# A change to a kernel

A Trainium2 kernel in raw Bass. Each change is traced through the code before it is run; then its result is given, and at the end why.

## The inputs

From the reference program:

~~~python
kernel_name = 'mk_flamingo_gated_d1_seqx_r4_a90fb8'
~~~

The reference program's inputs, by name, type and shape:

~~~text
x: float32 [2, 1024, 256]
ctx_1024: float32 [2, 77, 256]
g_xattn: float32 [1]
g_ffn: float32 [1]
L0_xattn_Wq: float32 [256, 256]
L0_xattn_bq: float32 [256]
L0_xattn_Wk: float32 [256, 256]
L0_xattn_bk: float32 [256]
L0_xattn_Wv: float32 [256, 256]
L0_xattn_bv: float32 [256]
L0_xattn_Wo: float32 [256, 256]
L0_xattn_bo: float32 [256]
L0_ffn_Wg: float32 [256, 8]
L0_ffn_W1: float32 [8, 256, 512]
L0_ffn_W2: float32 [8, 256, 512]
L0_ffn_W3: float32 [8, 512, 256]
~~~

## The kernel

This version passes the check below. Parts that the changes do not touch are left out, as marked.

~~~python
from contextlib import ExitStack
import concourse.bass as bass
from concourse import mybir
P = 128
ALU = mybir.AluOpType
ACT = mybir.ActivationFunctionType
AX_X = mybir.AxisListType.X
F32 = mybir.dt.float32
BF16 = mybir.dt.bfloat16
I32 = mybir.dt.int32
U32 = mybir.dt.uint32
F32R = mybir.dt.float32r
def middle(t, low, high):
    return low <= t < high if isinstance(t, int) else True
def run_steps(eng, step, first, last):
    with eng.Fori(first // 2, last // 2) as i:
        for parity in range(2):
            step(i * 2 + parity, parity, i)
def flamingo_layer(nc, x, ctx, g_xattn, g_ffn, wq, bq, wk, bk, wv, bv, wo, bo, wg, w1, w2, w3, out):
    B, S, D = x.shape
    KEYS = ctx.shape[1]
    HD = 16
    HEADS = D // HD
    E, _, HID = w1.shape
    DK = D // P
    HK = HID // P
    T = B * S
    TT = T // P
    HEADS_HALF = P // HD
    FLAT = HEADS * KEYS
    PCH = -(-FLAT // P)
    VW = HD + 1
    BANK_HEADS = 6
    TOPK = 2
    SQ = 1.0 / float(HD) ** 0.5
    EPS = 1e-5
    META = 4
    ROW = D + META
    CAPACITY = T + P
    XS_ROWS = E * CAPACITY + P
    NT = T * TOPK // P + E - 1
    GROUPS = ((0, TT // 2), (TT // 2, TT))
    NG = len(GROUPS)
    NGT = max(b - a for a, b in GROUPS)
    READY = [-(-(b * P * TOPK - E * (P - 1)) // P) for _, b in GROUPS[:-1]] + [NT]
    COLS = max(b - a for a, b in zip([0] + READY, READY))
    LOOP_A = (6, 12)
    LOOP_E = ((NT - 1 - (NT - 1 - 10) // 2 * 2, NT - 1),)
    SCHEDULE = ([("A", t) for t in range(LOOP_A[0])] + [("loop A",) + LOOP_A, ("top", 0, 0), ("top", 0, 1), ("A", 12),
# ... lines 50 to 55 left out
    SPLIT = (2, 2 + 2 * E)
    PIECE = 512
    PIECES = 3 * DK * HID // PIECE
    AHEAD = list(SCHEDULE)
    AHEAD.remove(("A", TT + 2))
    AHEAD.insert(AHEAD.index(("A", TT + 1)) + 1, ("A", TT + 2))
    RANK_EXPERT_STEP = 2
    RANK_STEP = 12
    assert HID == PIECE and PIECES == 6 and HK * D == 2 * PIECE
    assert B == 2 and S % P == 0 and DK == 2 and HEADS == 16 and TT % 2 == 0 and NT % 2 == 1
    head0 = [c * P // KEYS for c in range(PCH)]
    heads_in = [min(c * P + P - 1, FLAT - 1) // KEYS - head0[c] + 1 for c in range(PCH)]
    SPAN = max(heads_in)
    xs = nc.dram_tensor("sorted_rows", (XS_ROWS, ROW), F32).ap()
    acc = nc.dram_tensor("accumulator", (T + P, D), F32).ap()
    vflat_dram = nc.dram_tensor("values_by_head", (B, PCH * P, VW), F32).ap()
    with ExitStack() as stack:
        def sb(name, shape, dt=F32):
            return stack.enter_context(nc.sbuf_tensor(name, shape, dt))
        def sem(name):
            return stack.enter_context(nc.semaphore(name))
        bank = [stack.enter_context(nc.psum_tensor(f"bank{i}", [P, 512], F32)) for i in range(6)]
        score_banks = stack.enter_context(nc.psum_tensor("score_banks", [P, 2, 512], F32))
        ident = sb("ident", [P, P])
        ones_f = sb("ones_f", [P, P])
        before_b = sb("before_b", [P, P], BF16)
        ones_b = sb("ones_b", [P, P], BF16)
        kmask = sb("kmask", [P, HEADS_HALF])
        vmask = sb("vmask", [P, PCH, SPAN])
        expert_step_c = sb("expert_step_c", [P, NG, E])
        desc = sb("desc", [P, E])
# ... lines 87 to 90 left out
        wqo_sb = sb("wqo_sb", [P, 2, DK, D])
        wq_sb, wo_sb = wqo_sb[:, 0, :, :], wqo_sb[:, 1, :, :]
        wg_sb = sb("wg_sb", [P, DK, E])
        bq_sb = sb("bq_sb", [P, DK])
        bk_sb = sb("bk_sb", [P, DK])
# ... lines 96 to 107 left out
        def setup_buffer(words, partitions=P):
            setup_at[0] -= words
            return low_area[0:partitions, setup_at[0]:setup_at[0] + words]
        ctx_sb = setup_buffer(B * D, KEYS).rearrange("p (b d) -> p b d", b=B)
        wk_sb, wv_sb = (setup_buffer(DK * D).rearrange("p (k n) -> p k n", k=DK) for _ in range(2))
        bv_sb = setup_buffer(D, KEYS)
        ctxT = setup_buffer(DK * B * KEYS).rearrange("p (k n) -> p k n", k=DK)
        kT = setup_buffer(DK * B * KEYS).rearrange("p (k n) -> p k n", k=DK)
        v_sb = setup_buffer(B * HEADS * VW, KEYS).rearrange("p (b h w) -> p b h w", b=B, h=HEADS)
        vflat = setup_buffer(B * PCH * VW).rearrange("p (b c w) -> p b c w", b=B, c=PCH)
        assert setup_at[0] >= 0
        kblock = low_area[:, (E - 1) * low_words:].rearrange("p (b m h k) -> p b m h k", b=B, m=DK, h=HEADS_HALF)
        vblock = sb("vblock", [P, B, PCH, SPAN, VW])
        rows = sb("rows", [P, TT, ROW])
        x_sb = x1 = rows[:, :, 0:D]
# ... lines 123 to 129 left out
        xn, o_sb = small_area[:, 0:D], small_area[:, D:2 * D]
        xnT, qT, oT = (small_area[:, a * D:(a + 1) * D].rearrange("p (k n) -> p k n", k=DK) for a in range(2, 5))
        negmax = sb("negmax", [P, 2, HEADS])
        probs = sb("probs", [P, PCH * P])
        shifted = probs[:, 0:FLAT]
        before = shifted[:, 0:P]
        st1 = shifted[:, P:P + 6 * TT].rearrange("p (t s) -> p t s", t=TT)
        desc_i, cap_base_i, tile_no_i, tile_128_i = (
            shifted[:, (2 + a) * P:(2 + a) * P + n].bitcast(I32) for a, n in enumerate((E, E, NT, TT)))
        probsT = sb("probsT", [P, PCH + DK, P])
        rden = sb("rden", [P, 2, HEADS])
        st2 = sb("st2", [P, 2, 6])
# ... lines 142 to 144 left out
        shift2 = sb("shift2", [P, 2])
        xg = sb("xg", [P, D])
        logits = sb("logits", [P, TT, E])
        best = [sb(f"best{c}", [P, NGT]) for c in range(TOPK)]
# ... lines 149 to 171 left out
        NV = NG * E
        past_area = probsT[:, :, :].rearrange("p c n -> p (c n)")[:, 2 * D:]
        weighted_area = low_area[:, E * low_words:]
        assert max(E * TT, COLS * NV) <= (PCH + DK) * P - 2 * D
        tile_expert = sb("tile_expert", [P, NT])
        tile_expert_i = sb("tile_expert_i", [P, NT], I32)
# ... lines 178 to 182 left out
        silu = wqo_sb[:, 0, :, :].rearrange("p k n -> p (k n)")
        h = probs[:, 2 * ROW:2 * ROW + HID]
        xt = probs[:, 0:2 * ROW].rearrange("p (a f) -> p a f", a=2)
        assert 2 * ROW + HID <= PCH * P
        y_sb = [probsT[:, c * DK:(c + 1) * DK, :].rearrange("p k n -> p (k n)") for c in range(2)]
        weight1 = sb("weight1", [P, 2])
        weight = sb("weight", [P, NT])
# ... lines 190 to 222 left out
        shifted_ready = sem("shifted_ready")
        probs_ready = sem("probs_ready")
        probsT_in_psum = sem("probsT_in_psum")
        probsT_ready = sem("probsT_ready")
        pv_in_psum = sem("pv_in_psum")
        rden_ready = sem("rden_ready")
        o_ready = sem("o_ready")
        oT_in_psum = sem("oT_in_psum")
        oT_ready = sem("oT_ready")
        attn_in_psum = sem("attn_in_psum")
        x1_ready = sem("x1_ready")
        st2_ready = sem("st2_ready")
# ... lines 235 to 239 left out
        acc_written = sem("acc_written")
        xg_ready = sem("xg_ready")
        logits_in_psum = sem("logits_in_psum")
        rstd2_ready = sem("rstd2_ready")
        rows_kept = sem("rows_kept")
        pv_bank_read = sem("pv_bank_read")
        stats1_ready = sem("stats1_ready")
        xn_scale_ready = sem("xn_scale_ready")
# ... lines 248 to 250 left out
        ranks_in_psum = sem("ranks_in_psum")
# ... lines 252 to 272 left out
        out_written = sem("out_written")
        bank_x, bank_o, bank_pv = bank[0], bank[1], bank[2]
        bank_p = [bank[3], bank[4]]
        scores_last = bank[5]
        logits_psum = bank_pv[:, HEADS * VW:HEADS * VW + E]
        ranks_psum = bank_pv[:, 512 - 2 * NGT * E:512].rearrange("p (a t e) -> p a t e", a=2, e=E)
        assert HEADS * VW + E <= 512 - 2 * NGT * E
        q_psum = bank_x[:, D:2 * D].rearrange("p (k n) -> p k n", k=DK)
        pv_psum = bank_pv[:, 0:HEADS * VW].rearrange("p (h w) -> p h w", h=HEADS)
        N_POOL_SETUP = [0]
        u_psum, v_psum = score_banks[:, 0, :], score_banks[:, 1, :]
        xT_psum, hT_psum, y_psum = scores_last[:, 0:D], bank_x[:, :], bank_o[:, 0:D]
        def bcast(ap, axis, n):
            shape = list(ap.shape)
            shape.insert(axis, n)
            return ap.unsqueeze(axis).to_broadcast(shape)
        def token_view(dram, b):
            return dram[b * S:(b + 1) * S, :].rearrange("(m p) d -> p m d", p=P)
        def tiles_of(tensor, b):
            return tensor[:, :, :].rearrange("p (m b) d -> p m b d", b=B)[:, :, b, :]
        def upper(ap):
            return ap.bitcast(BF16).rearrange("p (n two) -> p n two", two=2)[:, :, 1]
        def chunk_groups(t, g):
            if isinstance(t, int) and t > TT:
                return 3 * TT + t - TT
            return (t - 1) * 3 + g + 1
        block = stack.enter_context(nc.Block())
        @block.gpsimd
        def _(pool):
            def done(ins):
                N_POOL_SETUP[0] += 1
                ins.then_inc(pool_step, 1)
                pool.wait_ge(pool_step, N_POOL_SETUP[0])
            done(pool.memset(ones_f[:, :], 1.0))
            done(pool.affine_select(out=ident[:, :], in_=ones_f[:, :], compare_op=ALU.is_equal, fill=0.0,
                                    base=0, pattern=[[-1, P]], channel_multiplier=1))
            done(pool.affine_select(out=kmask[:, :], in_=ones_f[:, 0:HEADS_HALF], compare_op=ALU.is_ge, fill=0.0,
                                    base=0, pattern=[[-HD, HEADS_HALF]], channel_multiplier=1))
            done(pool.affine_select(out=kmask[:, :], in_=kmask[:, :], compare_op=ALU.is_ge, fill=0.0,
                                    base=HD - 1, pattern=[[HD, HEADS_HALF]], channel_multiplier=-1))
            for c in range(PCH):
                pool.affine_select(out=vmask[:, c, :], in_=ones_f[:, 0:SPAN], compare_op=ALU.is_ge, fill=0.0,
                                   base=c * P - KEYS * head0[c], pattern=[[-KEYS, SPAN]],
                                   channel_multiplier=1).then_inc(pool_step, 1)
            N_POOL_SETUP[0] += PCH
            pool.wait_ge(pool_step, N_POOL_SETUP[0])
            for c in range(PCH):
                pool.affine_select(out=vmask[:, c, :], in_=vmask[:, c, :], compare_op=ALU.is_ge, fill=0.0,
                                   base=KEYS * head0[c] + KEYS - 1 - c * P, pattern=[[KEYS, SPAN]],
                                   channel_multiplier=-1).then_inc(pool_step, 1)
            N_POOL_SETUP[0] += PCH
            pool.memset(probs[:, FLAT:PCH * P], 0.0).then_inc(pool_step, 1)
            pool.memset(scan_keep[:, :, :], 1.0).then_inc(pool_step, 1)
            pool.memset(expert_step_c[:, :, :], 1.0).then_inc(pool_step, 1)
# ... lines 327 to 348 left out
            def scale_x(t0, t1):
                var, std, shift = var1[:, t0:t1], rstd1[:, t0:t1], shift1[:, t0:t1]
                def scaled(ins):
                    scale_steps[0] += 1
                    ins.then_inc(xn_scale_ready, 1)
                    pool.wait_ge(xn_scale_ready, scale_steps[0])
                scaled(pool.tensor_tensor(var.unsqueeze(2), mv1[:, t0:t1, 1:2], eps[:, t0:t1].unsqueeze(2), ALU.add))
                scaled(pool.tensor_tensor(std, var, minus_half[:, t0:t1], ALU.pow))
                scaled(pool.tensor_tensor(shift.unsqueeze(2), mv1[:, t0:t1, 0:1], std.unsqueeze(2), ALU.mult))
                scaled(pool.tensor_scalar(shift, shift, -1.0, 0.0, ALU.mult, ALU.add))
            def normalise_x(t):
                if t >= 1:
                    pool.wait_ge(xnT_in_psum, t)
                pool.tensor_scalar(xn, x_sb[:, t, :], rstd1[:, t:t + 1], shift1[:, t:t + 1],
                                   ALU.mult, ALU.add).then_inc(xn_ready, 1)
            def residual(t):
                pool.tensor_tensor(x1[:, t, :], x_sb[:, t, :], bo_sb[:, :], ALU.add).then_inc(residual_ready, 1)
            def normalise_x1(t):
# ... lines 367 to 374 left out
                if t >= 1:
                    pool.wait_ge(probsT_in_psum, chunk_groups(t + 2, 2))
                pool.tensor_scalar(xg[:, :], x1[:, t, :], rstd2[:, p:p + 1], shift2[:, p:p + 1],
                                   ALU.mult, ALU.add).then_inc(xg_ready, 1)
            def keep_rows(t):
                p = t % 2
                pool.wait_ge(acc_written, 16 * (t + 1))
                pool.tensor_scalar(rows[:, t, 0:D], x1[:, t, :], rstd2[:, p:p + 1], shift2[:, p:p + 1],
                                   ALU.mult, ALU.add).then_inc(rows_kept, 1)
            def scatter(t):
                for c in range(TOPK):
                    pool.indirect_dma_start(
                        out=xs, out_offset=bass.IndirectOffsetOnAxis(ap=slot[c][:, t:t + 1].bitcast(U32), axis=0),
                        in_=rows[:, t, :], in_offset=None).then_inc(rows_scattered[0 if t < GROUPS[0][1] else 1], 16)
            def add_rows(j):
                pool.wait_ge(y_ready, j + 1)
                if j >= 1:
                    pool.wait_ge(y_added, j * 16)
                pool.indirect_dma_start(
                    out=acc, out_offset=bass.IndirectOffsetOnAxis(ap=ids[:, j:j + 1].bitcast(U32), axis=0),
                    in_=y_sb[j % 2], in_offset=None, compute_op=ALU.add).then_inc(y_added, 16)
            def load_high(e):
                if e >= 1:
                    pool.wait_ge(w_high_loaded, 16 * 3 * e)
                for w, at in ((w1[e], 0), (w2[e], 2), (w3[e], 4)):
                    pool.dma_start(wh_sb[:, e, at:at + 2, :].rearrange("p c n -> p (c n)").rearrange(
                        "p (k n) -> p k n", n=w.shape[1]), w.rearrange("(k p) n -> p k n", p=P)).then_inc(w_high_loaded, 16)
            def split_low(t):
                e, at = (t - SPLIT[0]) // 2, t % 2 * 3 + 2
                pool.wait_ge(w_high_loaded, 16 * 3 * (e + 1))
                pool.wait_ge(w_piece_loaded[2], (t - SPLIT[0] + 1) * 16)
                pool.tensor_tensor(wl_sb[:, e, at, :], w_piece[:, 2, :], wh_sb[:, e, at, :].bitcast(F32),
                                   ALU.subtract).then_inc(w_low_ready[2], 1)
# ... lines 408 to 420 left out
            for what, *at in AHEAD:
# ... lines 422 to 429 left out
                for t in steps:
                    if what in ("A", "loop A"):
# ... lines 432 to 445 left out
                        if SPLIT[0] <= t < SPLIT[1]:
                            split_low(t)
                        if t % 2 == 1 and (t + 1) // 2 < E:
                            load_high((t + 1) // 2)
                    n = 3 if what == "A" else 2
                    for u in to_scatter[:n]:
                        scatter(u)
                    del to_scatter[:n]
                    if what in ("E", "loop E") and t >= 1:
                        if t == 1:
                            pool.wait_ge(acc_written, 16 * (TT + 1))
                        add_rows(t - 1)
                if what == "slots" and at[1] == 1:
                    g = at[0]
                    pool.wait_ge(slots_ready, 2 * g + 2)
                    pool.wait_ge(rows_kept, GROUPS[g][1])
                    to_scatter += range(*GROUPS[g])
            assert not to_scatter
        @block.sync
        def _(sp):
# ... lines 466 to 472 left out
            for b in range(B):
                sp.dma_start(tiles_of(x_sb, b)[:, 1:, :], token_view(x_rows, b)[:, 1:, :]).then_inc(x_loaded[b], 16)
            for w, dst in ((wo, wo_sb), (wg, wg_sb[:, :, :])):
                sp.dma_start(dst, w.rearrange("(k p) n -> p k n", p=P)).then_inc(wo_loaded, 16)
            sp.wait_ge(v_ready, B + 1)
# ... lines 478 to 488 left out
            def store_x1(t):
                sp.wait_ge(x1_ready, t + 1)
                if t >= 1:
                    sp.wait_ge(acc_written, 16 * t)
                row = t % B * S + t // B * P
                sp.dma_start(acc[row:row + P, :], x1[:, t, :]).then_inc(acc_written, 16)
# ... lines 495 to 507 left out
            def load(j, parity, pair=None):
                if not isinstance(j, int) or j >= 2:
                    sp.wait_ge(xT_in_psum, j - 1)
                    sp.wait_ge(meta_ready, j - 1)
                row = sp.value_load(tile_row_i[0:1, bass.ds(j, 1)], min_val=0, max_val=XS_ROWS - P)
                sp.dma_start(xt[:, parity, :], xs[bass.ds(row, P), :]).then_inc(tile_loaded[parity], 16)
            sp.wait_ge(tables_ready, 1)
            sp.wait_ge(rows_scattered[0], 16 * TOPK * (GROUPS[0][1] - GROUPS[0][0]))
            sp.wait_ge(probsT_in_psum, 3 * TT)
            for j in range(2):
                load(j, j)
# ... lines 519 to 523 left out
            for j in range(2, READY[0]):
# ... lines 525 to 527 left out
                if j >= READY[0] - 3:
                    for e in range((j - READY[0] + 3) * 3, min((j - READY[0] + 4) * 3, E)):
                        n = sp.value_load(counts_i[0:1, e:e + 1], min_val=0, max_val=T)
                        sp.dma_start(xs[bass.ds(n + e * CAPACITY, P), :], pad_rows).then_inc(padding_written, 16)
# ... lines 532 to 543 left out
        def _(act):
            act.dma_start(bk_sb[:, :], bk.rearrange("(k p) -> p k", p=P), allow_slow_non_contiguous=True).then_inc(bk_loaded, 16)
            act.dma_start(bv_sb, bv.partition_broadcast(KEYS)).then_inc(bv_loaded, 16)
            act.dma_start(bq_sb[:, :], bq.rearrange("(k p) -> p k", p=P), allow_slow_non_contiguous=True).then_inc(bq_loaded, 16)
            act.dma_start(bo_sb[:, :], bo.partition_broadcast(P)).then_inc(bo_loaded, 16)
            act.dma_start(gates[:, 0:1], g_xattn.partition_broadcast(P)).then_inc(gates_loaded, 16)
# ... lines 550 to 552 left out
            def evacuate_xnT(t, parity):
                act.wait_ge(xnT_in_psum, t + 1)
                act.copy(xnT.rearrange("p k n -> p (k n)"), bank_x[:, 0:D]).then_inc(xnT_ready, 1)
            def bias_q(t):
                act.wait_ge(q_in_psum, t + 1)
                for k in range(DK):
                    ins = act.activation(qT[:, k, :], q_psum[:, k, :], ACT.Identity, bias=bq_sb[:, k:k + 1])
                ins.then_inc(q_ready, 1)
            def attention_step(t, parity, pair):
                other = 1 - parity
                if middle(t, 2, TT + 2):
                    act.wait_ge(oT_in_psum, t - 1)
                    act.copy(oT.rearrange("p k n -> p (k n)"), bank_o[:, 0:D]).then_inc(oT_ready, 1)
                if middle(t, 0, TT - 1):
                    evacuate_xnT(t + 1, other)
                for g in range(3):
                    of_probs = middle(t, 1, TT + 1)
                    if of_probs or (g == 2 and middle(t, 3, TT + 3)):
                        rows_too = g == 2 and middle(t, 3, TT + 3)
                        c0, c1 = 4 * g if of_probs else PCH, 4 * g + 4 if g < 2 or rows_too else PCH
                        act.wait_ge(probsT_in_psum, chunk_groups(t, g))
                        act.copy(probsT[:, c0:c1, :].rearrange("p k n -> p (k n)"),
                                 bank_p[(3 * other + g) % 2][:, (c0 - 4 * g) * P:(c1 - 4 * g) * P]).then_inc(probsT_ready, 1)
                if middle(t, 0, TT):
                    act.wait_ge(shifted_ready, t + 1)
                    act.activation(shifted, shifted, ACT.Exp, scale=SQ).then_inc(probs_ready, 1)
                if middle(t, 0, TT - 1):
                    bias_q(t + 1)
            evacuate_xnT(0, 0)
            act.wait_ge(bq_loaded, 16)
            bias_q(0)
            act.wait_ge(gates_loaded, 32)
            act.activation(tg[:, :], gates[:, :], ACT.Tanh).then_inc(tanh_ready, 1)
            def evacuate_xT(j, parity):
                act.wait_ge(xT_in_psum, j + 1)
                act.copy(xTh.rearrange("p k n -> p (k n)"), xT_psum).then_inc(xTh_ready, 1)
            def expert_step(j, parity, pair):
                other = 1 - parity
                if middle(j, 0, NT):
                    act.wait_ge(u_in_psum, j + 1)
                    if not isinstance(j, int) or j >= 1:
                        act.wait_ge(h_ready, j)
                    act.activation(silu, u_psum, ACT.Silu).then_inc(silu_ready, 1)
                if middle(j, 1, NT + 1):
                    act.wait_ge(hT_in_psum, j)
                    act.copy(hTh.rearrange("p k n -> p (k n)"), hT_psum).then_inc(hTh_ready, 1)
                if middle(j, 0, NT - 1):
                    evacuate_xT(j + 1, other)
                if middle(j, 1, NT + 1):
                    act.wait_ge(meta_ready, j)
                    act.wait_ge(y_in_psum, j)
                    if not isinstance(j, int) or j >= 3:
                        act.wait_ge(y_added, (j - 2) * 16)
                    act.activation(y_sb[other], y_psum, ACT.Copy, scale=weight[:, bass.ds(j - 1, 1)]).then_inc(y_ready, 1)
            def softmax_exp(g):
                act.wait_ge(gap_ready, g + 1)
                n = GROUPS[g][1] - GROUPS[g][0]
                act.activation(egap[:, 0:n], gap[:, 0:n], ACT.Exp).then_inc(egap_ready, 1)
            for what, *at in SCHEDULE:
                if what == "A":
                    attention_step(at[0], at[0] % 2, at[0] // 2)
                elif what == "loop A":
                    run_steps(act, attention_step, *at)
                elif what == "E":
                    if at[0] == 0:
                        evacuate_xT(0, 0)
                    expert_step(at[0], at[0] % 2, at[0] // 2)
                elif what == "loop E":
                    run_steps(act, expert_step, *at)
                elif what == "top" and at[1] == TOPK - 1:
                    softmax_exp(at[0])
        @block.tensor
        def _(pe):
            pe.wait_ge(pool_step, 2)
            pe.wait_ge(ctx_loaded, 16)
            for b in range(B):
                for k in range(DK):
                    at = (k * B + b) * KEYS
                    ins = pe.transpose(bank[0][:, at:at + KEYS], ctx_sb[:, b, k * P:(k + 1) * P], ident[0:KEYS, 0:KEYS])
            ins.then_inc(ctxT_in_psum, 1)
            pe.wait_ge(ctxT_ready, 1)
            pe.wait_ge(kv_weights_loaded, 32)
            for m in range(DK):
                for k in range(DK):
                    ins = pe.matmul(bank[1][:, m * B * KEYS:(m + 1) * B * KEYS], wk_sb[:, k, m * P:(m + 1) * P],
                                    ctxT[:, k, :], start=k == 0, stop=k == DK - 1)
            ins.then_inc(kT_in_psum, 1)
            for b in range(B):
                for k in range(DK):
                    ins = pe.matmul(bank[2][0:KEYS, b * D:(b + 1) * D], ctxT[:, k, b * KEYS:(b + 1) * KEYS],
                                    wv_sb[:, k, :], start=k == 0, stop=k == DK - 1)
            ins.then_inc(v_in_psum, 1)
            def transpose_xn(t, parity):
                pe.wait_ge(xn_ready, t + 1)
                for k in range(DK):
                    ins = pe.transpose(bank_x[:, k * P:(k + 1) * P], xn[:, k * P:(k + 1) * P], ident[:, :])
                ins.then_inc(xnT_in_psum, 1)
            def project_q(t, parity):
                pe.wait_ge(xnT_ready, t + 1)
                for m in range(DK):
                    for k in range(DK):
                        ins = pe.matmul(q_psum[:, m, :], wq_sb[:, k, m * P:(m + 1) * P], xnT[:, k, :],
                                        start=k == 0, stop=k == DK - 1)
                ins.then_inc(q_in_psum, 1)
            def rank_products(g):
                n = GROUPS[g][1] - GROUPS[g][0]
                pe.wait_ge(sel_ready, g + 1)
                for a, w in ((0, before_b), (1, ones_b)):
                    ins = pe.matmul(ranks_psum[:, a, 0:n, :], w[:, :], sel[:, 0:n, :].rearrange("p t e -> p (t e)"),
                                    start=True, stop=True)
                ins.then_inc(ranks_in_psum, 1)
            def attention_step(t, parity, pair):
                other = 1 - parity
                if middle(t, 0, TT):
                    pe.wait_ge(q_ready, t + 1)
                    if middle(t, 1, TT):
                        pe.wait_ge(shifted_ready, t)
                    for m, h0, h1 in ((0, 0, 6), (0, 6, 8), (1, 8, 12), (1, 12, 16)):
                        target = scores_last if h0 // BANK_HEADS == 2 else score_banks[:, h0 // BANK_HEADS, :]
                        at = h0 % BANK_HEADS * KEYS
                        half0 = m * HEADS_HALF
                        ins = pe.matmul(target[:, at:at + (h1 - h0) * KEYS], qT[:, m, :],
                                        kblock[:, parity, m, h0 - half0:h1 - half0, :].rearrange("p h k -> p (h k)"),
                                        start=True, stop=True)
                    ins.then_inc(scores_in_psum, 1)
                if middle(t, 2, TT + 2):
                    pe.wait_ge(o_ready, t - 1)
                    if middle(t, 3, TT + 2) and not (isinstance(t, int) and t < 3):
                        pe.wait_ge(x1_ready, t - 2)
                    for k in range(DK):
                        ins = pe.transpose(bank_o[:, k * P:(k + 1) * P], o_sb[:, k * P:(k + 1) * P], ident[:, :])
                    ins.then_inc(oT_in_psum, 1)
                if middle(t, 0, TT - 1):
                    transpose_xn(t + 1, other)
                if middle(t, 1, TT + 1):
                    pe.wait_ge(probs_ready, t)
                for g in range(3):
                    if g == 2 and middle(t, 2, TT + 2):
                        pe.wait_ge(oT_ready, t - 1)
                        for k in range(DK):
                            ins = pe.matmul(bank_o[:, D:2 * D], oT[:, k, :], wo_sb[:, k, :],
                                            start=k == 0, stop=k == DK - 1)
                        ins.then_inc(attn_in_psum, 1)
                    of_probs = middle(t, 1, TT + 1)
                    of_rows = g == 2 and middle(t, 3, TT + 3)
                    if of_probs or of_rows:
                        if middle(t, 2, TT + 3) or g == 2:
                            pe.wait_ge(probsT_ready, chunk_groups(t, g) - 2)
                        target = bank_p[(3 * other + g) % 2]
                        for c in range(4 * g, min(4 * g + 4, PCH)):
                            if of_probs:
                                ins = pe.transpose(target[:, (c % 4) * P:(c % 4 + 1) * P],
                                                   probs[:, c * P:(c + 1) * P], ident[:, :])
                        if of_rows:
                            pe.wait_ge(xg_ready, t - 2)
                            for k in range(DK):
                                at = (PCH + k) % 4 * P
                                ins = pe.transpose(target[:, at:at + P], xg[:, k * P:(k + 1) * P], ident[:, :])
                        ins.then_inc(probsT_in_psum, 1)
                if middle(t, 0, TT - 1):
                    project_q(t + 1, other)
                if middle(t, 1, TT + 3):
                    if middle(t, 2, TT + 3):
                        pe.wait_ge(pv_bank_read, t - 1)
                    if middle(t, 3, TT + 3):
                        pe.wait_ge(probsT_ready, chunk_groups(t, 2))
                        for k in range(DK):
                            ins = pe.matmul(logits_psum, probsT[:, PCH + k, :], wg_sb[:, k, :],
                                            start=k == 0, stop=k == DK - 1)
                        if isinstance(t, int) and t > TT:
                            ins.then_inc(pv_in_psum, 1)
                    if isinstance(t, int) and t == RANK_STEP:
                        rank_products(0)
                    if middle(t, 1, TT + 1):
                        pe.wait_ge(probsT_ready, t * 3)
                        for c in range(PCH):
                            ins = pe.matmul(bank_pv[:, head0[c] * VW:(head0[c] + heads_in[c]) * VW], probsT[:, c, :],
                                            vblock[:, other, c, 0:heads_in[c], :].rearrange("p s w -> p (s w)"),
                                            start=c == 0, stop=c == PCH - 1, skip_group_check=True)
                        ins.then_inc(pv_in_psum, 1)
            pe.wait_ge(kT_ready, 1)
            pe.wait_ge(v_ready, B)
            transpose_xn(0, 0)
            pe.wait_ge(wq_loaded, 16)
            project_q(0, 0)
            pe.wait_ge(wo_loaded, 32)
            pe.wait_ge(blocks_ready, 2 * B)
            def transpose_x(j, parity):
                pe.wait_ge(tile_loaded[parity], (j // 2) * 16 + 16)
                for k in range(DK):
                    ins = pe.transpose(xT_psum[:, k * P:(k + 1) * P], xt[:, parity, k * P:(k + 1) * P], ident[:, :])
                ins.then_inc(xT_in_psum, 1)
            wh_upper = wh_sb[:, :, :, :].bitcast(BF16).rearrange("p e c (n two) -> p e c n two", two=2)
            def products(psum, high, low, e, piece0, finished, low_ready=None, count=None):
                chunks = high.shape[1]
                width = psum.shape[1]
                at = [(piece0 + k * width // PIECE, k * width % PIECE) for k in range(chunks)]
                for k, (c, n) in enumerate(at):
                    pe.matmul(psum, high[:, k, :], wh_sb[:, bass.ds(e, 1), c, n:n + width], start=k == 0, stop=False)
                for k, (c, n) in enumerate(at):
                    pe.matmul(psum, upper(high[:, k, :]), wl_sb[:, bass.ds(e, 1), c, n:n + width], start=False, stop=False)
                if low_ready is not None:
                    pe.wait_ge(low_ready, count)
                for k, (c, n) in enumerate(at):
                    ins = pe.matmul(psum, low[:, k, :], wh_upper[:, bass.ds(e, 1), c, n:n + width, 1],
                                    start=False, stop=k == chunks - 1)
                ins.then_inc(finished, 1)
            def expert_of(j):
                return pe.value_load(tile_expert_i[0:1, bass.ds(j, 1)], min_val=0, max_val=E - 1)
            def expert_step(j, parity, e, e_before):
                other = 1 - parity
                e_next = None
                if middle(j, 0, NT):
                    pe.wait_ge(xTl_ready, j + 1)
                    products(u_psum, xTh, xTl, e, 0, u_in_psum)
                if middle(j, 1, NT + 1):
                    if isinstance(j, int) and j == NT:
                        pe.wait_ge(h_ready, NT)
                    for k in range(HK):
                        ins = pe.transpose(hT_psum[:, k * P:(k + 1) * P], h[:, k * P:(k + 1) * P], ident[:, :])
                    ins.then_inc(hT_in_psum, 1)
                if middle(j, 0, NT):
                    products(v_psum, xTh, xTl, e, 2, v2_in_psum)
                if isinstance(j, int) and j == RANK_EXPERT_STEP:
                    pe.wait_ge(pv_bank_read, TT + 2)
                    rank_products(1)
                if middle(j, 0, NT - 1):
                    e_next = expert_of(j + 1)
                    transpose_x(j + 1, other)
                if middle(j, 1, NT + 1):
                    if not isinstance(j, int) or j >= 2:
                        pe.wait_ge(y_ready, j - 1)
                    pe.wait_ge(hTh_ready, j)
                    products(y_psum, hTh, hTl, e_before, 4, y_in_psum, hTl_ready, j)
                return e_next
            e_before = e = None
            for what, *at in SCHEDULE:
                if what == "A":
                    if at[0] == 1:
                        pe.wait_ge(blocks_ready, 3 * B)
                    attention_step(at[0], at[0] % 2, at[0] // 2)
                elif what == "loop A":
                    run_steps(pe, attention_step, *at)
                elif what == "E":
                    if at[0] == 0:
                        pe.wait_ge(tables_ready, 1)
                        for k in range(3):
                            pe.wait_ge(w_low_ready[k], 2 * E)
                        pe.wait_ge(shifted_ready, TT)
                        transpose_x(0, 0)
                        e = expert_of(0)
                    if at[0] == 1:
                        pe.wait_ge(x1_ready, TT)
                    if at[0] == READY[0] - 1:
                        pe.wait_ge(tables_ready, 2)
                    e_before, e = e, expert_step(at[0], at[0] % 2, e, e_before)
                elif what == "loop E":
                    kept = [pe.alloc_register(f"expert_kept{i}") for i in range(2)]
                    for reg, value in zip(kept, (e_before, e)):
                        pe.reg_mov(reg, value)
                    def kept_expert(i):
                        return bass.RuntimeValue.of_register_unchecked(kept[i]).with_bounds(min_val=0, max_val=E - 1)
                    with pe.Fori(at[0] // 2, at[1] // 2) as i:
                        e_before, e = kept_expert(0), kept_expert(1)
                        for parity in range(2):
                            e_before, e = e, expert_step(i * 2 + parity, parity, e, e_before)
                        for reg, value in zip(kept, (e_before, e)):
                            pe.reg_mov(reg, value)
                    e_before, e = kept_expert(0), kept_expert(1)
        @block.vector
        def _(dve):
            steps = [0]
            def done(ins):
                steps[0] += 1
                ins.then_inc(dve_step, 1)
                dve.wait_ge(dve_step, steps[0])
            dve.memset(v_sb[:, :, :, HD:VW], 1.0).then_inc(v_ready, 1)
            dve.memset(vflat[:, :, :, :], 0.0).then_inc(vflat_cleared, 1)
            def stats_x(tiles):
                for t in tiles:
                    ins = dve.bn_stats(st1[:, t, :], x_sb[:, t, :])
                return ins
            def mean_variance(t0, t1):
                for t in range(t0, t1):
                    ins = dve.bn_aggr(mv1[:, t, :], st1[:, t, :])
                ins.then_inc(stats1_ready, 1)
            dve.wait_ge(x_first_loaded, 16 * B)
            done(stats_x(range(B)))
            mean_variance(0, B)
            dve.wait_ge(bk_loaded, 16)
            dve.wait_ge(kT_in_psum, 1)
            for m in range(DK):
                ins = dve.tensor_scalar(kT[:, m, :], bank[1][:, m * B * KEYS:(m + 1) * B * KEYS], bk_sb[:, m:m + 1],
                                        None, ALU.add)
            ins.then_inc(kT_ready, 1)
            dve.wait_ge(x_loaded[0], 16)
            stats_x(range(B, TT, B))
            dve.wait_ge(kT_ready, 1)
            dve.wait_ge(v_in_psum, 1)
            dve.wait_ge(bv_loaded, 16)
            for b in range(B):
                dve.tensor_tensor(v_sb[:, b, :, 0:HD], bank[2][0:KEYS, b * D:(b + 1) * D].rearrange("p (h d) -> p h d", h=HEADS),
                                  bv_sb[:, :].rearrange("p (h d) -> p h d", h=HEADS), ALU.add).then_inc(v_ready, 1)
            dve.wait_ge(pool_step, N_POOL_SETUP[0])
            for b in range(B):
                for m in range(DK):
                    dve.tensor_tensor(kblock[:, b, m, :, :], bcast(kT[:, m, b * KEYS:(b + 1) * KEYS], 1, HEADS_HALF),
                                      bcast(kmask[:, :], 2, KEYS), ALU.mult).then_inc(blocks_ready, 1)
            dve.wait_ge(x_loaded[1], 16)
            done(stats_x(range(B + 1, TT, B)))
            mean_variance(B, TT)
            def value_blocks():
                dve.wait_ge(vflat_loaded, 32 * B)
                for b in range(B):
                    dve.tensor_tensor(vblock[:, b], bcast(vflat[:, b, :, :], 2, SPAN),
                                      bcast(vmask[:, :, :], 3, VW), ALU.mult).then_inc(blocks_ready, 1)
            dve.wait_ge(tanh_ready, 1)
            def attention_step(t, parity, pair):
                other = 1 - parity
                if middle(t, 3, TT + 3):
                    dve.wait_ge(st2_ready, t - 2)
                if middle(t, 5, TT + 3):
                    dve.wait_ge(rstd2_ready, (t - 4) * 3)
                if middle(t, 2, TT + 2):
                    dve.wait_ge(pv_in_psum, t - 1)
                    dve.reciprocal(rden[:, parity:parity + 1, :],
                                   pv_psum[:, :, HD:VW].rearrange("p h o -> p o h")).then_inc(rden_ready, 1)
                if middle(t, 3, TT + 3):
                    dve.bn_aggr(mv2[:, other, :], st2[:, other, :]).then_inc(stats_ready, 1)
                if middle(t, 2, TT + 2):
                    dve.wait_ge(rden_ready, t - 1)
                    dve.tensor_tensor(o_sb.rearrange("p (h d) -> p h d", h=HEADS), pv_psum[:, :, 0:HD],
                                      bcast(rden[:, parity, :], 2, HD), ALU.mult).then_inc(o_ready, 1)
                if middle(t, 2, TT + 4):
                    if not middle(t, 2, TT + 2):
                        dve.wait_ge(pv_in_psum, t - 1)
                    if isinstance(t, int) and t == RANK_STEP + 1:
                        copy_ranks(0)
                    if middle(t, 4, TT + 4):
                        dve.tensor_copy(logits[:, bass.ds(t - 4, 1), :], logits_psum.unsqueeze(1)).then_inc(pv_bank_read, 1)
                    else:
                        dve.engine_nop().then_inc(pv_bank_read, 1)
                if middle(t, 0, TT):
                    dve.wait_ge(scores_in_psum, t + 1)
# ... lines 897 to 899 left out
                    nm2 = negmax[:, parity, 2 * BANK_HEADS:HEADS]
                    dve.tensor_reduce(nm01, s01, AX_X, ALU.max, negate=True)
                    dve.tensor_reduce(nm2, s2, AX_X, ALU.max, negate=True).then_inc(max_ready, 1)
                    dve.wait_ge(max_ready, t + 1)
                    if middle(t, 1, TT):
                        dve.wait_ge(probsT_in_psum, t * 3)
                    cut = 2 * BANK_HEADS * KEYS
                    for b in range(2):
# ... lines 908 to 912 left out
                if middle(t, 2, TT + 2):
                    dve.wait_ge(attn_in_psum, t - 1)
                    dve.wait_ge(residual_ready, t)
                    dve.scalar_tensor_tensor(out=x1[:, bass.ds(t - 2, 1), :], in0=bank_o[:, D:2 * D].unsqueeze(1),
                                             scalar=tg[:, 0:1], in1=x1[:, bass.ds(t - 2, 1), :],
                                             op0=ALU.mult, op1=ALU.add).then_inc(x1_ready, 1)
# ... lines 919 to 926 left out
            def split_low(t, parity, pair, k):
                if k == 0:
                    dve.wait_ge(w_high_loaded, pair * 16 * 3)
                dve.wait_ge(w_piece_loaded[k], (t - SPLIT[0] + 1) * 16)
                at = bass.ds(pair - 1, 1)
                dve.tensor_tensor(wl_sb[:, at, 3 * parity + k, :], w_piece[:, k, :].unsqueeze(1),
                                  wh_sb[:, at, 3 * parity + k, :].bitcast(F32), ALU.subtract).then_inc(w_low_ready[k], 1)
            def top(g, c):
# ... lines 935 to 938 left out
                if c == 0:
                    dve.wait_ge(pv_bank_read, t1 + 2)
                done(dve.tensor_reduce(best[c][:, 0:n], source, AX_X, ALU.max))
                done(dve.tensor_tensor(tmp, source, bcast(best[c][:, 0:n], 2, E), ALU.is_equal))
# ... lines 943 to 951 left out
            def copy_ranks(g):
                n = GROUPS[g][1] - GROUPS[g][0]
                dve.wait_ge(ranks_in_psum, g + 1)
                done(dve.tensor_copy(ranks[:, :, 0:n, :], ranks_psum[:, :, 0:n, :]))
# ... lines 956 to 981 left out
            def weights(g):
                t0, t1 = GROUPS[g]
                n = t1 - t0
                kept = rows[:, t0:t1, :]
                dve.wait_ge(egap_ready, g + 1)
                done(dve.tensor_scalar(esum[:, 0:n], egap[:, 0:n], 1.0, None, ALU.add))
                done(dve.reciprocal(p1[:, 0:n], esum[:, 0:n]))
                done(dve.tensor_scalar(p1g[:, 0:n], p1[:, 0:n], tg[:, 1:2], None, ALU.mult))
                done(dve.tensor_tensor(kept[:, :, D + 3:D + 4], p1g[:, 0:n].unsqueeze(2), egap[:, 0:n].unsqueeze(2), ALU.mult))
                dve.tensor_tensor(kept[:, :, D + 2:D + 3], p1g[:, 0:n].unsqueeze(2), kept[:, :, D + 3:D + 4], ALU.subtract)
                done(dve.tensor_scalar(kept[:, :, D + 1:D + 2], key[0][:, 0:n].unsqueeze(2), -1.0, float(E), ALU.mult, ALU.add))
                dve.engine_nop().then_inc(slots_ready, 1)
# ... lines 994 to 1044 left out
            def meta(j, parity):
                dve.wait_ge(tile_loaded[parity], (j // 2) * 16 + 16)
                dve.tensor_scalar(weight1[:, parity:parity + 1], xt[:, parity, D + 1:D + 2], tile_expert[:, bass.ds(j, 1)],
                                  xt[:, parity, D + 2:D + 3], ALU.is_equal, ALU.mult).then_inc(weight1_ready, 1)
                dve.wait_ge(weight1_ready, j + 1)
                dve.tensor_tensor(weight[:, bass.ds(j, 1)], weight1[:, parity:parity + 1], xt[:, parity, D + 3:D + 4], ALU.add)
                dve.tensor_copy(ids[:, bass.ds(j, 1)], xt[:, parity, D:D + 1].bitcast(I32)).then_inc(meta_ready, 1)
            def low_xT(j, parity):
                dve.wait_ge(xTh_ready, j + 1)
                dve.tensor_tensor(xTl.rearrange("p k n -> p (k n)"), xT_psum,
                                  xTh.rearrange("p k n -> p (k n)").bitcast(F32),
                                  ALU.subtract).then_inc(xTl_ready, 1)
            def expert_step(j, parity, pair):
                other = 1 - parity
                if middle(j, 0, NT):
                    if isinstance(j, int) and j == 0:
                        dve.wait_ge(probs_ready, TT)
                    meta(j, parity)
                if middle(j, 1, NT + 1):
# ... lines 1064 to 1071 left out
                if middle(j, 0, NT - 1):
                    low_xT(j + 1, other)
            for what, *at in AHEAD:
                if what == "A":
# ... lines 1076 to 1092 left out
_INS = ['x', 'ctx_1024', 'g_xattn', 'g_ffn', 'L0_xattn_Wq', 'L0_xattn_bq', 'L0_xattn_Wk', 'L0_xattn_bk', 'L0_xattn_Wv',
        'L0_xattn_bv', 'L0_xattn_Wo', 'L0_xattn_bo', 'L0_ffn_Wg', 'L0_ffn_W1', 'L0_ffn_W2', 'L0_ffn_W3']
_OUTS = [((2, 1024, 256), 'float32')]
def kernel(**inputs):
# ... lines 1097 to 1102 left out
    for name in _INS:
        a = _np.ascontiguousarray(inputs[name])
        arrays[f"in_{name}_dram"] = a
        args.append(nc.dram_tensor(f"in_{name}_dram", a.shape, _mybir.dt.from_np(a.dtype), kind="ExternalInput").ap())
    for i, (shape, dtype) in enumerate(_OUTS):
        dt = _mybir.dt.from_np(_np.dtype(dtype))
        args.append(nc.dram_tensor(f"out_{i}_dram", shape, dt, kind="ExternalOutput").ap())
    flamingo_layer(nc, *args)
    r = _run(nc, [arrays], core_ids=[0])
    got = tuple(r.results[0][f"out_{i}_dram"] for i in range(len(_OUTS)))
    return got[0]
~~~

## The check

Each version is built for the chip and then run in the instruction-level simulator with its race detector on. The run must end, and the outputs must be finite and agree with the reference within bounds. A version can fail by a data race, a semaphore race, a deadlock, NaN or inf, wrong values, a read of memory that it has not written, or a refusal by the build. The simulator fills memory that was never written with NaN and refuses most reads of bytes that still belong to an earlier tile. The race detector takes semaphore waits and drains, with what follows from them, as order. Queue order serves between TensorE's matmuls and transposes, except in the row-tile case below; on another engine it does not order a compute instruction's write after an earlier compute instruction's read, whatever the distance. It also counts as data races, when nothing orders them, two engines on one PSUM bank and 32-partition quadrant, reads included; two matmuls from different row tiles of one tiling mode into one bank and quadrant; and two Pool instructions in which different Q7 cores both read or both write the same 16 partitions, the cores being counted from each operand's start partition. A wait on an engine's compute instruction covers its earlier compute instructions. Most reads of SBUF or PSUM bytes last written under another tensor's name are refused, padding included.

## Change 1, to the kernel above

~~~diff
--- before.py
+++ after.py
@@ -684,52 +684,62 @@
                     ins.then_inc(oT_in_psum, 1)
                 if middle(t, 0, TT - 1):
                     transpose_xn(t + 1, other)
-                if middle(t, 1, TT + 1):
-                    pe.wait_ge(probs_ready, t)
-                for g in range(3):
-                    if g == 2 and middle(t, 2, TT + 2):
-                        pe.wait_ge(oT_ready, t - 1)
-                        for k in range(DK):
-                            ins = pe.matmul(bank_o[:, D:2 * D], oT[:, k, :], wo_sb[:, k, :],
-                                            start=k == 0, stop=k == DK - 1)
-                        ins.then_inc(attn_in_psum, 1)
-                    of_probs = middle(t, 1, TT + 1)
-                    of_rows = g == 2 and middle(t, 3, TT + 3)
-                    if of_probs or of_rows:
-                        if middle(t, 2, TT + 3) or g == 2:
-                            pe.wait_ge(probsT_ready, chunk_groups(t, g) - 2)
-                        target = bank_p[(3 * other + g) % 2]
-                        for c in range(4 * g, min(4 * g + 4, PCH)):
-                            if of_probs:
-                                ins = pe.transpose(target[:, (c % 4) * P:(c % 4 + 1) * P],
-                                                   probs[:, c * P:(c + 1) * P], ident[:, :])
-                        if of_rows:
-                            pe.wait_ge(xg_ready, t - 2)
-                            for k in range(DK):
-                                at = (PCH + k) % 4 * P
-                                ins = pe.transpose(target[:, at:at + P], xg[:, k * P:(k + 1) * P], ident[:, :])
-                        ins.then_inc(probsT_in_psum, 1)
+                transpose_group(t, other, 0)
+                transpose_group(t, other, 1)
+                values(t, other, 0, 4)
+                transpose_group(t, other, 2)
+                if middle(t, 2, TT + 2):
+                    pe.wait_ge(oT_ready, t - 1)
+                    for k in range(DK):
+                        ins = pe.matmul(bank_o[:, D:2 * D], oT[:, k, :], wo_sb[:, k, :],
+                                        start=k == 0, stop=k == DK - 1)
+                    ins.then_inc(attn_in_psum, 1)
+                values(t, other, 4, 8)
                 if middle(t, 0, TT - 1):
                     project_q(t + 1, other)
-                if middle(t, 1, TT + 3):
-                    if middle(t, 2, TT + 3):
+                values(t, other, 8, PCH)
+                if middle(t, 3, TT + 3):
+                    pe.wait_ge(probsT_ready, chunk_groups(t, 2))
+                    if not middle(t, 1, TT + 1):
                         pe.wait_ge(pv_bank_read, t - 1)
-                    if middle(t, 3, TT + 3):
-                        pe.wait_ge(probsT_ready, chunk_groups(t, 2))
-                        for k in range(DK):
-                            ins = pe.matmul(logits_psum, probsT[:, PCH + k, :], wg_sb[:, k, :],
-                                            start=k == 0, stop=k == DK - 1)
-                        if isinstance(t, int) and t > TT:
-                            ins.then_inc(pv_in_psum, 1)
-                    if isinstance(t, int) and t == RANK_STEP:
-                        rank_products(0)
-                    if middle(t, 1, TT + 1):
-                        pe.wait_ge(probsT_ready, t * 3)
-                        for c in range(PCH):
-                            ins = pe.matmul(bank_pv[:, head0[c] * VW:(head0[c] + heads_in[c]) * VW], probsT[:, c, :],
-                                            vblock[:, other, c, 0:heads_in[c], :].rearrange("p s w -> p (s w)"),
-                                            start=c == 0, stop=c == PCH - 1, skip_group_check=True)
-                        ins.then_inc(pv_in_psum, 1)
+                    for k in range(DK):
+                        ins = pe.matmul(logits_psum, probsT[:, PCH + k, :], wg_sb[:, k, :],
+                                        start=k == 0, stop=k == DK - 1)
+                    ins.then_inc(pv_in_psum, 1)
+                if isinstance(t, int) and t == RANK_STEP:
+                    rank_products(0)
+            def transpose_group(t, other, g):
+                of_probs = middle(t, 1, TT + 1)
+                of_rows = g == 2 and middle(t, 3, TT + 3)
+                if not (of_probs or of_rows):
+                    return
+                if of_probs and g == 0:
+                    pe.wait_ge(probs_ready, t)
+                if middle(t, 2, TT + 3) or g == 2:
+                    pe.wait_ge(probsT_ready, chunk_groups(t, g) - 2)
+                target = bank_p[(3 * other + g) % 2]
+                for c in range(4 * g, min(4 * g + 4, PCH)):
+                    if of_probs:
+                        ins = pe.transpose(target[:, (c % 4) * P:(c % 4 + 1) * P],
+                                           probs[:, c * P:(c + 1) * P], ident[:, :])
+                if of_rows:
+                    pe.wait_ge(xg_ready, t - 2)
+                    for k in range(DK):
+                        at = (PCH + k) % 4 * P
+                        ins = pe.transpose(target[:, at:at + P], xg[:, k * P:(k + 1) * P], ident[:, :])
+                ins.then_inc(probsT_in_psum, 1)
+            def values(t, other, c0, c1):
+                if not middle(t, 1, TT + 1):
+                    return
+                if c0 == 0 and middle(t, 2, TT + 1):
+                    pe.wait_ge(pv_bank_read, t - 1)
+                pe.wait_ge(probsT_ready, chunk_groups(t, (c1 - 1) // 4))
+                for c in range(c0, c1):
+                    ins = pe.matmul(bank_pv[:, head0[c] * VW:(head0[c] + heads_in[c]) * VW], probsT[:, c, :],
+                                    vblock[:, other, c, 0:heads_in[c], :].rearrange("p s w -> p (s w)"),
+                                    start=c == 0, stop=c == PCH - 1, skip_group_check=True)
+                if c1 == PCH and not middle(t, 3, TT + 3):
+                    ins.then_inc(pv_in_psum, 1)
             pe.wait_ge(kT_ready, 1)
             pe.wait_ge(v_ready, B)
             transpose_xn(0, 0)
~~~

### Trace

1. The hunk, in order, in the PE `attention_step` and the two functions it now calls.
 - The `probs_ready` wait moves into `transpose_group(..., 0)`.
 - The three transpose groups (`bank_p`, `probsT_in_psum`) become calls. Group 2 now comes before the `bank_o[:, D:2 * D]` product and its `attn_in_psum`.
 - The PV products (`bank_pv` columns 0:272, reading `probsT` and `vblock`) are cut into chunks 0-3, 4-7 and 8 to `PCH`, placed between the other work.
 - The wait on `pv_bank_read` moves to chunk 0, or to the logits when there is no PV.
 - The logits products (`logits_psum`, also in `bank_pv`) move from before PV to after it, and carry `pv_in_psum` for every t from 3.
 - `rank_products(0)` (`ranks_psum`, the tail of `bank_pv`) moves from before PV to the very end of step 12.

2. Sizes. The output shape gives B=2, S=1024, D=256, so T=2048, TT=16, DK=2, VW=17 and HEADS*VW=272. ACT copies `probsT[:, 8:12]` when rows are included, and `probsT` has PCH+DK chunks, so PCH=10. `GROUPS` is (0,8),(8,16), so NGT=8. The loop covers t=6..11 and t=12 is static.

3. Do the names resolve? `transpose_group` and `values` are defined after `attention_step`, but before the schedule loop calls it, in the same enclosing function. This closes.

4. Does the count of `pv_in_psum` hold? t=1 and t=2: `c1 == PCH and not middle(t, 3, TT + 3)` increments from PV. t=3..5: the logits increment once and PV does not. In the loop `middle` is True for a runtime t, so only the logits increment. t=12..16: logits. t=17, 18: PV returns at once and the logits increment. The total is 18, with value t after step t, as before. DVE waits for t-1 in its step t, so the values match.

5. Are the `probsT_ready` waits right? `chunk_groups(t, (c1 - 1) // 4)` gives groups 0, 1 and 2 for c1=4, 8, 10. At t=1 these are 1, 2, 3; at t=9 they are 25, 26, 27; at t=16 they are 46, 47, 48. ACT makes those copies after `probsT_in_psum` reaches the same numbers. For chunks 0-3 the group 0 transposes are already issued, and likewise for the later pieces. At t=17 the logits wait for 49 and at t=18 for 50, both of which ACT makes from group 2 with rows. No cycle arises here.

6. Can ACT overwrite `probsT` of step t while PV still reads it? The next copy of group 0 waits for `chunk_groups(t + 1, 0)`, an increment on a PE transpose issued after all products of step t, and a wait on that instruction covers the earlier ones. The logits chunks 10 and 11 are rewritten only by group 2 of the next step, covered in the same way.

7. Does the later `bank_o` product deadlock? Group 2 waits for `xg_ready` t-2, which concerns tile t-3. Its x1 is made in DVE step t-1 from the `attn_in_psum` of PE step t-1. The visible DVE work it needs in step t, `bn_aggr`, waits only for `pv_in_psum` t-1, given at the end of PE step t-1. Nothing visible needs the attention product of step t. The body of `normalise_x1` is partly left out. The product itself still follows `oT_ready`, and the reuse of `bank_o` is guarded by `x1_ready` t-2 at the oT transposes.

8. Does splitting PV disturb the accumulation bits? Chunk 0 has `start`, which by the Trainium skill's page "PSUM — Partial Sum Buffer" clears the bits of the whole bank in the written quadrants. Between chunks 0 and 9 PE writes only `bank_p`, `bank_o` and `bank_x`. The logits' `start` comes after chunk 9 and clears bits, not data. The rank products start after the logits are finished. Values stay right.

9. Is chunk 0 of step t ordered after DVE's reads of the last PV and logits? `if c0 == 0 and middle(t, 2, TT + 1): pe.wait_ge(pv_bank_read, t - 1)`. DVE's logits copy (or nop for t=2,3) in step t brings it to t-1. For the copy, that increment covers the earlier DVE reads. For the nops, `rden_ready` and the later `o_sb` read matter: the nop is an engine instruction behind the read, in unchanged code. At t=16 the wait is 15. At t=17 and 18 the logits wait for 16 and 17. Ordered.

10. Is DVE's step t+1 ordered after everything PE writes to `bank_pv` in step t? For PV and the logits, yes: the increment sits on the last logits product. For t=12 there is one more writer after it:
 `ins.then_inc(pv_in_psum, 1)`
 `if isinstance(t, int) and t == RANK_STEP: rank_products(0)`.
 After this increment `pv_in_psum` is 12, and only then PE issues two products into `ranks_psum`, columns above 272+E of the same `bank_pv`, on all 128 partitions.

11. What does DVE do at `pv_in_psum` = 12? In step 13 it runs `dve.wait_ge(pv_in_psum, t - 1)` with t-1=12, then `dve.reciprocal(...)` from `pv_psum`, then `tensor_tensor` from `pv_psum`. Both read `bank_pv` in all four quadrants. Its wait `dve.wait_ge(ranks_in_psum, g + 1)` stands in `copy_ranks(0)`, called after both of those reads. The other waits before the reciprocal are `st2_ready` 11 and `rstd2_ready` 27; neither semaphore is incremented by these PE products.

12. Could PE be held instead? `rank_products` waits only for `sel_ready` >= 1. The line that increments it is left out. In the previous order PE waited for it before the PV of step 12, and DVE's step 13 reads waited on that PV, so the increment must precede those reads in DVE's program, or the passing kernel would hang. It therefore cannot order the rank products after the reciprocal. The next `pv_bank_read` wait on PE is in step 13, after the rank products.

13. Previously `rank_products(0)` stood before the PV whose last product incremented `pv_in_psum`, so the wait for 12 covered it. That cover is gone. Disjoint columns do not help: the same skill page says a TensorE write and a VectorE read in one bank and quadrant collide whichever bytes they touch, and the check counts such a pair.

14. Second rank group: `rank_products(1)` is in `expert_step`, unchanged, behind `pv_bank_read` TT+2=18. It closes.

15. Weighing: counts, waits and accumulation bits hold, and no cycle appears. The unordered pair is the rank products of PE step 12 against DVE's reciprocal and `o_sb` product of step 13, in `bank_pv`. It is missing from the order on every schedule, so a detector working from semaphores should report it. The forecast is a PSUM bank race.

Verdict before the run: it fails with a data race (chance of passing: 5 in 100).

### Result

The version failed with a data race.

~~~text
PsumBankConflict: PSUM bank conflict (core 0): DVE READ(bank2) and the earlier PE WRITE(bank2) both use PSUM bank 2, partitions 0-31, and nothing orders them: the earlier instruction is PE instruction #474 and engine DVE is only synchronized with PE instructions through #472.
Prior Instruction I-2157 :  PE Matmult out=[dt.float32@bank2_set+448:[[512, 128], [1, 64]]] in=[dt.bfloat16@sel_set:[[64, 128], [1, 64]], dt.bfloat16@ones_b_set:[[128, 128], [1, 128]]] start_tensor_calc=True stop_tensor_calc=True tile_size=(128, 128) tile_position=(0, 0)  update:S[ranks_in_psum]++1
Current Instruction I-5094 : DVE Reciprocal wait:S[pv_in_psum]>=12 out=[dt.float32@rden_set+16:[[32, 128], [1, 16]]] in=[dt.float32@bank2_set+16:[[512, 128], [17, 16]]]  update:S[rden_ready]++1
~~~

## Trying a fix

Steps 10 and 11 already found this. The prior matmult, PE #474 on `bank2` at +448 with `ones_b`, is the second rank product; DVE's `Reciprocal` waits only for `pv_in_psum` 12, covering PE through #472. The rank products must precede that increment.

~~~diff
--- before.py
+++ after.py
@@ -699,4 +699,6 @@
                     project_q(t + 1, other)
                 values(t, other, 8, PCH)
+                if isinstance(t, int) and t == RANK_STEP:
+                    rank_products(0)
                 if middle(t, 3, TT + 3):
                     pe.wait_ge(probsT_ready, chunk_groups(t, 2))
@@ -707,6 +709,4 @@
                                         start=k == 0, stop=k == DK - 1)
                     ins.then_inc(pv_in_psum, 1)
-                if isinstance(t, int) and t == RANK_STEP:
-                    rank_products(0)
             def transpose_group(t, other, g):
                 of_probs = middle(t, 1, TT + 1)
~~~

Both rank products now stand after the last PV chunk and before the logits, whose last product raises `pv_in_psum` to 12, so the reciprocal's wait covers them. Their `start` comes after PV is summed, and the logits' `start` clears bits, not rank data. The `sel_ready` wait again holds back that increment, as in the passing kernel. Counts stay the same. The main risk is a second fault in the reordered transposes or split PV that this race hid. Chance of passing: 90 in 100.

The patched version passed the check.

The run confirms that the race is gone and that no other fault shows; the patched version was not run on a chip. It cures the fault: DVE's existing wait now covers both rank products. It gives up their place at the end of step 12, so the increment of `pv_in_psum` to 12 again stands behind `sel_ready`, and the logits of step 12, which preceded the rank products in the passing kernel, now stand behind it too. "must precede that increment" is false: DVE could wait for `ranks_in_psum` before the reciprocal. The message prints only the `pv_in_psum` wait on the `Reciprocal`; DVE also passes its `st2_ready` and `rstd2_ready` waits before it.

## Why change 1 failed

The deciding rule is that a TensorE write and a VectorE read in one bank and quadrant conflict even at disjoint columns. The Trainium skill's page "PSUM — Partial Sum Buffer" states it. Before the change, the PV products followed the rank products and their last one gave the increment. A chip is exposed too: the page says an overlap raises `PSUM_COLLISION` and mostly spoils the reads. The overlap depends on timing and was not run.

The trace in hindsight. The forecast was right, and by the real cause. Steps 10 and 11 decided it, and step 13 correctly named the lost cover.

Step 7 is false where it says `bn_aggr` "waits only for `pv_in_psum` t-1". DVE also waits before it for `st2_ready` t-2 and, from t=5, `rstd2_ready` (t-4)*3, as step 11 itself lists at t=13 (11 and 27). Step 10's "the increment sits on the last logits product" holds only from t=3: at t=1 and t=2 it sits on the last PV product, as step 4 counts.

Step 7 also rested on `normalise_x1`, partly left out, and step 12 on the unseen increment of `sel_ready`. The message settles the latter doubt: nothing orders the rank matmul against the reciprocal. The patched version keeps the moved attention product, and its run ended, so the check found no deadlock in that order.

To carry over. When a shared completion increment, or a write that it covered, moves, list every PE write into the same PSUM bank and 32-partition quadrant that now stands after the increment. Check that some wait still orders each one against the other engine's access, even where the columns are disjoint.
